# A change to a kernel

A Trainium2 kernel in raw Bass. Each change is traced through the code before it is run; then its result is given, and at the end why.

## The inputs

From the reference program:

~~~python
kernel_name = 'mk_conv_preact_d2_conv_nchw64_25e247'
~~~

The reference program's inputs, by name, type and shape:

~~~text
x: float32 [16, 64, 112, 112]
L0_conv_conv_w: float32 [4, 64, 64, 3, 3]
L0_conv_att_w1: float32 [16, 64]
L0_conv_att_w2: float32 [4, 16]
L1_conv_w1: float32 [2, 4, 16, 16]
L1_conv_w2: float32 [2, 4, 16, 16]
L1_conv_b1: float32 [2, 4, 16]
L1_conv_b2: float32 [2, 4, 16]
~~~

## The kernel

This version passes the check below. Parts that the changes do not touch are left out, as marked.

~~~python
import concourse.bass as bass
from concourse import mybir
from contextlib import ExitStack
import numpy as np
B, C, H, W = 16, 64, 112, 112
NEXP = 4
HID = 16
HW = H * W
PC = 32
UNITS = C // PC
HALF = H // 2
GROUP_N = 2 * HW
WP = W + 2
ROWS = 8
NCONV = H // ROWS
TAPS = 9 * C
NS1 = PC // 2
JG = 2
NG = W // (4 * JG)
NB = 3
ZW = NB * H
# ... lines 22 to 29 left out
RB = NB * 64
S5 = 5.0
EPS = 1e-5
def _constants():
# ... lines 34 to 51 left out
    def split(m):
        hi = m.astype(np.float16)
        return hi, (m - hi.astype(np.float64)).astype(np.float16)
# ... lines 55 to 75 left out
    uc, v = np.zeros((64, H), np.float32), np.zeros((64, EG, W), np.float16)
# ... lines 77 to 82 left out
    c["b2u"], c["b2v"] = uc, v.reshape(64, EG * W)
# ... lines 84 to 86 left out
    c["m1s"] = np.concatenate([np.repeat(np.repeat(m1[hp].reshape(2, 4), PC, 0), PC, 1) for hp in (0, 1)], 1)
# ... lines 88 to 92 left out
    ch = np.arange(128) % C
    c["selg"] = ((ch[:, None] // 2 == ch[None] // 2) / 4.0).astype(np.float32)
    c["selc"] = ((ch[:, None] == ch[None]) / 2.0).astype(np.float32)
    c["diag"] = (ch[:, None] == np.arange(C)[None]).astype(np.float32)
    pg = (np.arange(UNITS)[None] * PC + (np.arange(128) % PC)[:, None]) // 2
    c["pick"] = (pg[:, :, None] == np.arange(C // 2)).astype(np.float32).reshape(128, UNITS * C // 2)
    p32 = np.arange(C)[:, None]
# ... lines 100 to 104 left out
def dynconv_dtcwt_kernel(nc, A, out):
# ... lines 106 to 108 left out
    with ctx:
        def sb(name, shape, dt):
            return ctx.enter_context(nc.sbuf_tensor(name, shape, dt))
        loads = ("colf", "rowf", "lowf", "icol", "ilh", "ihh", "b2u", "b2v", "m1s", "m2s", "selg", "selc", "diag",
                 "pick", "gsel", "half", "b1", "b2", "aw1", "aw2", "cw")
# ... lines 114 to 116 left out
        b2U = sb("b2U", [64, C // EG, H], fp16)
        ones16 = sb("ones16", [128, 128], fp16)
        ones32 = sb("ones32", [W, 128], fp32)
# ... lines 120 to 122 left out
        x1 = sb("x1", [W, 2, H, C], fp16)
        T = sb("T", [H, 2, 2, W, PC], fp16)
        Y2 = sb("Y2", [128, 2, 2, W, PC], fp16)
        Y1 = sb("Y1", [128, 2, W, PC], fp16)
        zt = sb("zt", [128, JG, ZW], fp32)
        Z = sb("Z", [128, 2, 2, JG, ZW], fp16)
        rt = sb("rt", [128, 2 * JG, NB, HALF], fp32)
        R = sb("R", [128, 2, 2, 2 * JG, RB], fp16)
        lt = sb("lt", [H, RG, H], fp32)
        RP = sb("RP", [H, 2, PC // 2, H], fp16)
        ib = sb("ib", [W, 2 * EG * 2 * H], fp32)
        I = ib[:].bitcast(fp16).rearrange("p (s a c l h) -> p s a c l h", s=2, a=2, c=EG, l=2)
        sq = ib[:, 0:2 * ROWS * C].rearrange("p (s n) -> p s n", s=2)
        acc = ib[:, 2 * ROWS * C:3 * ROWS * C]
        O = sb("O", [H, 2, EG, W], fp32)
# ... lines 138 to 140 left out
        sm = sb("sm", [128, 32], fp32)
        gst = sb("gst", [128, 2, C // 2], fp32)
        gcol = sb("gcol", [128, 8, UNITS], fp32)
        junk = sb("junk", [128, C // 2], fp32)
        crow = sb("crow", [128, C], fp32)
        scol = sb("scol", [128, 4, UNITS], fp32)
        m0d = sb("m0d", [C, C], fp32)
        gd = sb("gd", [C, 2, C // 2], fp32)
        hb = k["m2s"][0:HID, :]
        MEAN, EX2, GM, GE2, CM, VAR, RS, POOL, SD = (sm[:, i:i + 1] for i in range(9))
        LOG, MX, NMX, SUM, RSUM, EXPD, AW = (sm[:, 10:14], sm[:, 14:15], sm[:, 15:16], sm[:, 16:17], sm[:, 17:18],
                                             sm[:, 20:24], sm[:, 24:28])
        TM = sm[:, 9:10]
# ... lines 154 to 160 stand in the diff
        xc_in = [ctx.enter_context(nc.semaphore(f"xc_in{s}")) for s in range(2)]
        xs_in = [ctx.enter_context(nc.semaphore(f"xs_in{s}")) for s in range(2)]
        o_out = [ctx.enter_context(nc.semaphore(f"o_out{s}")) for s in range(2)]
        block = ctx.enter_context(nc.Block())
        def bands(slot, part):
            return R[:, slot, part, :, :].rearrange("p j (b n) -> p j b n", b=NB)[:, :, :, 0:HALF]
        xin = A["x"].rearrange("b c (f n) -> b f c n", f=2)
# ... lines 168 to 177 stand in the diff
                    body(t * unroll + (first + o), o, t)
        @block.sync
        def _(sp):
            def load_chunk(n, q):
                for f in range(2):
                    c0 = (q % NCH) * CK
                    sp.dma_start(xc[64 * f:64 * f + 64, q % 2, :],
                                 xin[bass.ds(n, 1), f, :, c0:c0 + CK].rearrange("a c n -> (a c) n"))\
# ... lines 186 to 208 left out
            def store(n, u, p):
                def one(e, o, t):
                    sp.wait_ge(S["o_ready"], u * NE + e + 1)
                    sp.dma_start(outv[bass.ds(n, 1), :, bass.ds(e * EG + p * PC, EG), :].rearrange("a h c w -> (a h) c w"),
                                 O[:, o % 2, :, :]).then_inc(o_out[o % 2], 16)
                pairs(sp, 0, NE, one)
# ... lines 215 to 218 left out
            sp.dma_start(zt[:, :, :].rearrange("p a b -> p (a b)")[:, 0:512], A["m1raw"]).then_inc(S["consts_in"], 16)
# ... lines 220 to 233 left out
        def _(pe):
            mm = nc.tensor.matmul
            HI_LO = ((0, 0), (0, 1), (1, 0))
            def x1_channel(part, ch):
# ... lines 238 to 251 stand in the diff
                       start=first and part == 0, stop=last and part == 1, skip_group_check=True)
            def conv_bank(kk, slot):
                n, last = 0, 6 * (ROWS + 2) - 1
                for row in range(ROWS + 2):
                    lo, hi = max(row - 2, 0), min(row, ROWS - 1)
                    for dx in range(3):
                        w0 = (dx * 3 + lo - (row - 2)) * C
                        for part in range(2):
                            i = mm(PS[0:W, 6 + slot, lo * C:(hi + 1) * C],
                                   xs[:, bass.ds(kk * ROWS + row, 1), dx:dx + W].rearrange("p a w -> p (a w)"),
                                   w16[:, part, w0:w0 + (hi - lo + 1) * C], start=(n == 0), stop=(n == last),
                                   skip_group_check=True)
                            n += 1
                i.then_inc(S["conv_done"], 1)
            def column_step(u, p, s, bank, depth):
                if depth:
                    pe.wait_ge(S["t_hi"], u * NS1 + (s + 1 - depth))
                    pe.wait_ge(S["t_lo"], u * NS1 + (s + 1 - depth))
                for j in range(2):
                    a = 224 * j
                    ch = s * 2 + (p * PC + j)
                    mm(PS[0:H, bank, a:a + 224], x1_channel(0, ch), k["colf"][:, 0:224], start=True, stop=False,
                       skip_group_check=True)
                    mm(PS[0:H, bank, a:a + 224], x1_channel(1, ch), k["colf"][:, 0:224], start=False, stop=False,
                       skip_group_check=True)
# ... lines 277 to 290 stand in the diff
                    mm(o[:, 112:336], st[1][0], f[:, 0:224], start=True, stop=False, skip_group_check=True)
                    mm(o[:, 112:336], st[1][1], f[:, 0:224], start=False, stop=False, skip_group_check=True)
                    i = mm(o[:, 224:336], st[1][0], f[:, 224:336], start=False, stop=True, skip_group_check=True)
                i.then_inc(S["s2_done"], 1)
            def mix1(u, p, g, slot, reuse):
                pe.wait_ge(S["z_hi"], u * NG + g + 1)
                if reuse:
                    pe.wait_ge(S["r_full"], u * NG + g)
                for n, (dpart, wpart, hp) in enumerate((d, w, q) for d, w in HI_LO for q in range(2)):
                    if n == 4:
                        pe.wait_ge(S["z_lo"], u * NG + g + 1)
                    for jj in range(2):
                        r = slice(64 * jj, 64 * jj + 64)
# ... lines 304 to 310 stand in the diff
                    pe.wait_ge(S["y_lo"], u * NG + g)
                for parts in (HI_LO[:2], HI_LO[2:]):
# ... lines 313 to 326 stand in the diff
                i.then_inc(S["m2_done"], 1)
            def rows_low(u, e):
                if e >= 2:
                    pe.wait_ge(S["i_hi"], u * NE + e - 1)
                    pe.wait_ge(S["i_lo"], u * NE + e - 1)
                for c in range(EG):
                    a, ch = 224 * (c % 2), e * EG + c
                    for n, (dpart, f) in enumerate(HI_LO):
                        mm(PS[0:W, I_BANKS[e % 2] + c // 2, a:a + 112], T[:, dpart, 0, :, ch], RP[:, f, ch // 2, :],
                           start=(c % 2 == 0 and n == 0), stop=False, skip_group_check=True)
            def rows_high(u, e):
                for c in range(EG):
                    a, ch, bank = 224 * (c % 2), e * EG + c, I_BANKS[e % 2] + c // 2
                    lo, hi = PS[0:W, bank, a:a + 112], PS[0:W, bank, a + 112:a + 224]
                    for dpart in range(2):
                        mm(lo, Y1[:, dpart, :, ch], k["ilh"][:], start=False, stop=False, skip_group_check=True)
                    n = 0
                    for hp in range(2):
                        for dpart, f in HI_LO:
                            n += 1
                            i = mm(hi, Y2[:, dpart, hp, :, ch], k["ihh"][:, f * 224 + hp * 112:f * 224 + hp * 112 + 112],
                                   start=False, stop=(n == 6 and c % 2 == 1), skip_group_check=True)
                i.then_inc(S["i1_done"], 1)
            def cols_residual(u, p, e):
                if e >= 2:
                    pe.wait_ge(S["o_ready"], u * NE + e - 1)
                bank = F_BANKS[e % 2]
                mm(PS[0:H, bank, 0:EG * W], b2U[:, p * NE + e, :], k["b2v"][:], start=True, stop=False,
                   skip_group_check=True)
                for c in range(EG):
                    for dpart in range(2):
                        mm(PS[0:H, bank, 112 * c:112 * c + 112], x1[:, dpart, :, p * PC + e * EG + c],
                           k["icol"][:, 336:448], start=False, stop=False, skip_group_check=True)
            def cols_bands(u, e):
                pe.wait_ge(S["i_hi"], u * NE + e + 1)
                pe.wait_ge(S["i_lo"], u * NE + e + 1)
                for c in range(EG):
                    for dpart, band, f in ((0, 0, 0), (0, 0, 112), (1, 0, 0), (0, 1, 224), (1, 1, 224)):
                        i = mm(PS[0:H, F_BANKS[e % 2], 112 * c:112 * c + 112], I[:, e % 2, dpart, c, band, :],
                               k["icol"][:, f:f + 112], start=False,
                               stop=(band == 1 and dpart == 1 and c == EG - 1), skip_group_check=True)
                i.then_inc(S["f_done"], 1)
            def mixing(u, p, early, between):
# ... lines 370 to 402 stand in the diff
                small()
                for e in range(NE - 1):
                    if e >= 1:
# ... lines 406 to 421 stand in the diff
            attention_hidden(0)
            attention_logits(0)
            with pe.Fori(0, B) as b:
                u0, u1 = b * UNITS, b * UNITS + 1
                pe.wait_ge(S["a_chain"], (b + 1) * A_LINKS)
# ... lines 427 to 430 left out
                pe.wait_ge(S["x1_lo"], b * NCONV + 1)
                channel_sums(0, first=True)
                def conv(kk, o, t):
                    conv_bank(kk, o)
                    pe.wait_ge(S["x1_lo"], b * NCONV + kk)
                    channel_sums(kk - 1)
                pairs(pe, 2, NCONV, conv)
                pe.wait_ge(S["m0_diag"], b + 1)
# ... lines 439 to 470 stand in the diff
            def t_hi(u, s, bank):
# ... lines 472 to 484 stand in the diff
                if reuse:
                    act.wait_ge(S["r_lo"], u * NG + g)
# ... lines 487 to 498 stand in the diff
                    .then_inc(S["rp_hi"], 1)
            def i_hi(u, e):
                act.wait_ge(S["i1_done"], u * NE + e + 1)
                if e >= 2:
                    act.wait_ge(S["f_done"], u * NE + e - 1)
                copy(I[:, e % 2, 0, :, :, :].rearrange("p (a c) l h -> p a (c l h)", a=2),
                     PS[0:W, I_BANKS[e % 2]:I_BANKS[e % 2] + 2, 0:448])\
                    .then_inc(S["i_hi"], 1)
            def ring_hi(nn, q, slot, xslot, stacked):
                act.wait_ge(S["chunk_norm"], nn * NCH + q + 1)
                if stacked is not None:
                    act.wait_ge(xs_in[slot], (nn * XS_CHUNKS[slot] + stacked) * 64)
                copy(xring[:, slot, 0, :, 1:1 + W], xc[:, xslot, :].rearrange("p (r w) -> p r w", r=CH))\
# ... lines 512 to 518 stand in the diff
                    ring_hi(nn, 0, 0, 1, None)
                def step(g, o, t):
# ... lines 521 to 527 stand in the diff
                        ring_hi(nn, t * 2 + 1 + e, 1 - e, e, t + e)
# ... lines 529 to 543 stand in the diff
            def expo(nn):
                act.wait_ge(S["a_chain"], nn * A_LINKS + A_LOGITS)
                nc.scalar.activation(EXPD, LOG, ACT.Exp, bias=NMX, accum_out=SUM).then_inc(S["expd"], 1)
            for q in range(NCH):
                ring_hi(0, q, q % 2, (q + 1) % 2, q // 2 if q >= 2 else None)
            expo(0)
# ... lines 550 to 556 stand in the diff
                mixing(u0, 0, b + 1)
                inverse(u0, 0, lambda: None)
                mixing(u1, 1, b + 1)
                inverse(u1, 1, lambda: expo(b + 1))
        @block.vector
        def _(dve):
            v = nc.vector
            def tt(o, a, b_, op):
                return v.tensor_tensor(o, a, b_, op)
            def chain(name, per, nn):
                state = [0]
                def link(build):
                    if state[0]:
                        dve.wait_ge(S[name], nn * per + state[0])
                    state[0] += 1
                    build().then_inc(S[name], 1)
                def last():
# ... lines 574 to 576 left out
                link.last, link.state = last, state
                return link
            def measure(nn, g, slot, half, count):
                if half == 0:
                    dve.wait_ge(xc_in[slot], (nn * NCH + count) * 32)
                v.bn_stats(bst[:, bass.ds(g, 1), :].rearrange("p a n -> p (a n)"),
                           xc[:, slot, half * (CK // 2):(half + 1) * (CK // 2)]).then_inc(S["bst_done"], 1)
            def normalise(nn, slot, count):
                dve.wait_ge(xc_in[slot], (nn * NCH + count) * 32)
                v.tensor_scalar(xc[:, slot, :], xc[:, slot, :], GM, RS, ALU.subtract, ALU.mult)\
                    .then_inc(S["chunk_norm"], 1)
            def moments(nn, link):
                dve.wait_ge(S["bst_done"], (nn + 1) * 2 * NCH)
                dve.nop(nofuse=True)
                link(lambda: v.bn_aggr(sm[:, 0:2], bst[:, :, :].rearrange("p a n -> p (a n)")))
# ... lines 592 to 598 stand in the diff
            def pooled(nn, link):
                dve.wait_ge(S["pow0"], nn + 1)
                link(lambda: tt(SD, VAR, RS, ALU.mult))
# ... lines 602 to 611 stand in the diff
                dve.wait_ge(S["expd"], nn + 1)
                mid = wc[:, 4 * C:5 * C]
                ops = [lambda: v.reciprocal(RSUM, SUM), lambda: v.tensor_scalar(AW, EXPD, RSUM, None, ALU.mult),
                       lambda: v.tensor_scalar(wc[:], k["cw"][:, 0:TAPS], AW[:, 0:1], None, ALU.mult)]
                ops += [lambda e=e: v.scalar_tensor_tensor(wc[:], k["cw"][:, e * TAPS:(e + 1) * TAPS], AW[:, e:e + 1],
                                                           wc[:], ALU.mult, ALU.add) for e in range(1, NEXP)]
                ops += [lambda: v.scalar_tensor_tensor(mid, k["diag"][:], SD, mid, ALU.mult, ALU.add),
                        lambda: v.tensor_copy(w16[:, 0, :], wc[:]),
                        lambda: tt(w16[:, 1, :], wc[:], w16[:, 0, :], ALU.subtract)]
# ... lines 621 to 623 left out
            def gn1_steps(b, link):
                MU, SQ, VR, RSTD, SHIFT = (gcol[:, i, :] for i in range(5))
                dve.wait_ge(S["sumsq_done"], b + 1)
                ops = [lambda i=i: v.tensor_reduce(gst[:, i, :], PS[:, i, :].rearrange("p (r g c) -> p g r c", r=ROWS, c=2),
# ... lines 628 to 632 left out
                ops += [lambda: tt(VR, MU, MU, ALU.mult),
                        lambda: tt(VR, SQ, VR, ALU.subtract),
# ... lines 635 to 641 left out
                dve.wait_ge(S["pow1"], b + 1)
                link(lambda: tt(SHIFT, MU, RSTD, ALU.mult))
                link(lambda: v.tensor_scalar_mul(scol[:, 0, :], RSTD, 1.0 / (S5 * S5)))
                yield
                link(lambda: v.tensor_scalar_mul(scol[:, 1, :], SHIFT, -SUMS["mix"]))
                link(lambda: v.tensor_scalar_mul(scol[:, 2, :], SHIFT, -SUMS["hh"]))
# ... lines 648 to 650 left out
                for i, col in enumerate((RSTD, SHIFT)):
                    link(lambda: tt(gd[:, i, :].rearrange("p (u g) -> p u g", u=UNITS), sel,
                                    col[0:C, :].unsqueeze(2).to_broadcast([C, UNITS, PC // 2]), ALU.mult))
                assert link.state[0] == G_ROWS
                yield
            def gn1_rows(b, link):
                dve.wait_ge(S["scale_row"], b + 1)
                link(lambda: v.tensor_copy(gst[:, :, :].rearrange("p a g -> p (a g)"), PS[:, 5, C:2 * C]))
# ... lines 659 to 666 stand in the diff
            def t_lo(u, s, bank):
                dve.wait_ge(S["t_hi"], u * NS1 + s + 1)
                hi, lo = (T[:, i, :, :, bass.ds(s * 2, 2)].rearrange("p l w c -> p c (l w)") for i in range(2))
                tt(lo, PS[0:H, bank, 0:448].rearrange("p (c n) -> p c n", c=2), hi, ALU.subtract).then_inc(S["t_lo"], 1)
            def z_split(u, g, slot, reuse=True):
                dve.wait_ge(S["z_full"], u * NG + g + 1)
                if reuse:
                    dve.wait_ge(S["m1_done"], u * NG + g - 1)
                v.tensor_copy(Z[:, slot, 0, :, :], zt[:, :, :]).then_inc(S["z_hi"], 1)
                dve.wait_ge(S["z_hi"], u * NG + g + 1)
                tt(Z[:, slot, 1, :, :], zt[:, :, :], Z[:, slot, 0, :, :], ALU.subtract).then_inc(S["z_lo"], 1)
            def r_hi(u, g, slot, reuse=True):
                dve.wait_ge(S["r_full"], u * NG + g + 1)
# ... lines 680 to 693 stand in the diff
                g0 = r * RG + p * (PC // 2)
                tt(lt[:], k["lowf"][:].unsqueeze(1).to_broadcast([H, RG, H]),
                   gst[0:H, 0, bass.ds(g0, RG)].unsqueeze(2).to_broadcast([H, RG, H]), ALU.mult)\
                    .then_inc(S["rp_full"], 1)
            def i_lo(u, e):
                dve.wait_ge(S["i_hi"], u * NE + e + 1)
                hi, lo = (I[:, e % 2, i, :, :, :].rearrange("p (a c) l h -> p a (c l h)", a=2) for i in range(2))
                tt(lo, PS[0:W, I_BANKS[e % 2]:I_BANKS[e % 2] + 2, 0:448], hi, ALU.subtract).then_inc(S["i_lo"], 1)
            def output(u, p, e):
# ... lines 703 to 705 left out
                v.scalar_tensor_tensor(O[:, e % 2, :, :],
                                       PS[0:H, F_BANKS[e % 2], 0:EG * W].rearrange("p (c w) -> p c w", c=EG),
                                       1.0 / (S5 * S5), crow[0:H, c0:c0 + EG].unsqueeze(2).to_broadcast([H, EG, W]),
                                       ALU.mult, ALU.add).then_inc(S["o_ready"], 1)
            def mixing(u, p, nn, before_scales, between):
# ... lines 711 to 721 left out
                def step(g, o, t, reuse=True):
                    z_split(u, g, o % 2)
                    r_hi(u, g - 1, (o + 1) % 2, reuse)
                    y_lo(u, g - 2)
# ... lines 726 to 734 left out
                between()
                pairs(dve, 2, NG, step, unroll=4, skip=1)
                r_hi(u, NG - 1, 1)
# ... lines 738 to 753 stand in the diff
                if p == 0:
                    z_split(u + 1, 0, 0, False)
                output(u, p, NE - 1)
                small(NE - 1)
# ... lines 758 to 760 left out
            v.memset(R[:, 0, :, :, :].rearrange("p b c d -> p (b c d)"), 0.0)
            v.memset(R[:, 1, :, :, :].rearrange("p b c d -> p (b c d)"), 0.0).then_inc(S["pads"], 1)
# ... lines 763 to 768 left out
            raw = zt[:, :, :].rearrange("p a b -> p (a b)")
            raw2 = rt[:, :, :, :].rearrange("p a b c -> p (a b c)")
            for p in range(UNITS):
                for hp in range(2):
                    a = (p * 2 + hp) * 128
                    slink(tt(raw[:, a:a + 128], raw[:, a:a + 128], k["m1s"][:, hp * 128:hp * 128 + 128], ALU.mult))
                    slink(v.tensor_copy(m1w[:, p, hp, 0, :], raw[:, a:a + 128]))
                    slink(tt(m1w[:, p, hp, 1, :], raw[:, a:a + 128], m1w[:, p, hp, 0, :], ALU.subtract))
                a = p * 128
                slink(tt(raw2[:, a:a + 128], raw2[:, a:a + 128], k["m2s"][:], ALU.mult))
                slink(v.tensor_copy(m2w[:, p, 0, :], raw2[:, a:a + 128]))
                slink(tt(m2w[:, p, 1, :], raw2[:, a:a + 128], m2w[:, p, 0, :], ALU.subtract))
            for g in range(C // EG):
# ... lines 782 to 784 left out
                slink(tt(raw2[32:64, 256:368], wc[32:64, 0:H], b2U[32:64, g, :], ALU.subtract))
                slink(v.tensor_copy(b2U[32:64, g, :], raw2[32:64, 256:368]))
            assert n_setup[0] == N_SETUP
            def setup_attention(link):
# ... lines 789 to 794 left out
                logits(0, link)
                for _ in kernel_steps(0, link):
                    pass
                link.last()
            for g in range(2 * NCH):
                q = g // 2
                measure(0, g, q % 2, g % 2, q // 2 + 1)
            setup_attention(chain("a_chain", A_LINKS, 0))
# ... lines 803 to 814 stand in the diff
                link = chain("a_chain", A_LINKS, nn)
                def rows():
                    gn1_rows(b, glink)
                    glink.last()
                mixing(u0, 0, nn, rows, lambda: None)
                moments(nn, link)
                def small0(e):
                    if e == -1:
                        variance(nn, link)
                    if e == 5:
                        pooled(nn, link)
                inverse(u0, 0, small0)
                mixing(u1, 1, nn, lambda: None, lambda: hidden(nn, link))
                steps = [None]
                def small1(e):
                    if e == -1:
                        logits(nn, link)
# ... lines 832 to 836 left out
                inverse(u1, 1, small1)
                for _ in steps[0]:
                    pass
                link.last()
        @block.gpsimd
        def _(pool):
            v = nc.gpsimd
            def conv(b, kk, slot, first=False):
                pool.wait_ge(S["sq_done"], b * NCONV + kk + 1)
                if first:
                    v.tensor_copy(acc, sq[:, slot, :]).then_inc(S["acc_done"], 1)
                else:
                    pool.wait_ge(S["acc_done"], b * NCONV + kk)
                    v.tensor_tensor(acc, acc, sq[:, slot, :], ALU.add).then_inc(S["acc_done"], 1)
# ... lines 851 to 853 left out
            def r_lo(u, g, slot):
                pool.wait_ge(S["r_hi"], u * NG + g + 1)
                v.tensor_tensor(bands(slot, 1), rt[:, :, :, :], bands(slot, 0), ALU.subtract).then_inc(S["r_lo"], 1)
            def ring_lo(nn, q, slot, xslot):
                pool.wait_ge(S["chunk_hi"], nn * NCH + q + 1)
                v.tensor_tensor(xring[:, slot, 1, :, 1:1 + W], xc[:, xslot, :].rearrange("p (r w) -> p r w", r=CH),
                                xring[:, slot, 0, :, 1:1 + W], ALU.subtract).then_inc(S["chunk_lo"], 1)
            def rp_lo(u, r):
                pool.wait_ge(S["rp_hi"], u * NR + r + 1)
                o = bass.ds(r * RG, RG)
                v.tensor_tensor(RP[:, 1, o, :].rearrange("p g h -> p (g h)"), lt[:].rearrange("p g h -> p (g h)"),
                                RP[:, 0, o, :].rearrange("p g h -> p (g h)"), ALU.subtract).then_inc(S["rp_lo"], 1)
            def mixing(u, p, nn):
                r_lo(u, 0, 0)
                rp_lo(u, 0)
                if p == 1:
# ... lines 870 to 876 stand in the diff
                        ring_lo(nn, t * 2 + 1 + e, 1 - e, e)
                pairs(pool, 2, NG, step, unroll=4)
            v.memset(xs[:, :, :].rearrange("p r w -> p (r w)"), 0.0).then_inc(S["pads"], 1)
            power("pow0", "a_chain", A_VARIANCE, RS, VAR, k["half"][:])
            for q in range(NCH):
                ring_lo(0, q, q % 2, (q + 1) % 2)
            with pool.Fori(0, B) as b:
                conv(b, 0, 0, True)
                conv(b, 1, 1)
                pairs(pool, 2, NCONV, lambda kk, o, t: conv(b, kk, o))
                power("pow1", "g_chain", b * G_LINKS + G_POW, gcol[:, 3, :], gcol[:, 2, :],
                      k["half"][:].to_broadcast([128, UNITS]))
                for p in range(UNITS):
                    u = b * UNITS + p
                    mixing(u, p, b + 1)
                    if p == 0:
                        power("pow0", "a_chain", (b + 1) * A_LINKS + A_VARIANCE, RS, VAR, k["half"][:])
def _layout(a):
# ... lines 895 to 897 left out
    d["x"] = np.ascontiguousarray(x).reshape(B, C, HW)
    t = cw.transpose(2, 0, 4, 3, 1)[:, :, :, ::-1, :].reshape(C, NEXP * TAPS)
    d["cw"] = np.concatenate([t, t], 0)
    d["aw1"], d["aw2"] = a["L0_conv_att_w1"].T, a["L0_conv_att_w2"].T
# ... lines 902 to 913 left out
    d["b1"] = np.stack([np.tile(b1.reshape(2, C)[:, u * PC:(u + 1) * PC].reshape(-1), 2) for u in range(UNITS)], 1)
    bb = b2.reshape(2, C // EG, EG)
    d["b2"] = np.stack([bb[q % 2, :, cc] for _ in range(4) for cc in range(EG) for q in range(4)], 0)
    return {n: np.ascontiguousarray(v) for n, v in d.items()}
def kernel(**inputs):
# ... lines 919 to 924 left out
    out = nc.dram_tensor("out", (B, C, H, W), mybir.dt.float32, kind="ExternalOutput").ap()
# ... lines 926 to 928 left out
~~~

## The check

Each version is built for the chip and then run in the instruction-level simulator with its race detector on. The run must end, and the outputs must be finite and agree with the reference within bounds. A version can fail by a data race, a semaphore race, a deadlock, NaN or inf, wrong values, a read of memory that it has not written, or a refusal by the build. The simulator fills memory that was never written with NaN and refuses most reads of bytes that still belong to an earlier tile.

## Change 1, to the kernel above

~~~diff
--- before.py
+++ after.py
@@ -154,7 +154,7 @@
         PS = ctx.enter_context(nc.psum_tensor("PS", [128, 8, 512], fp32))
         names = """consts_in bst_done pads setup_chain chunk_norm chunk_hi chunk_lo
             a_chain groups pow0 att1 logits expd
-            conv_done x1_lo sq_done acc_done sumsq_done m0_diag g_chain pow1 scale_row
+            conv_done x1_lo sq_done acc_done x1_last sumsq_done m0_diag g_chain pow1 scale_row
             s1_done t_hi t_lo s2_done z_full z_hi z_lo m1_done r_full r_hi r_lo m2_done y2_hi y_hi y_lo
             rp_full rp_hi rp_lo i1_done i_hi i_lo f_done o_ready""".split()
         S = {n: ctx.enter_context(nc.semaphore(n)) for n in names}
@@ -168,10 +168,13 @@
         outv = out.rearrange("b c h w -> b h c w")
         A_MOMENTS, A_VARIANCE, A_POOLED, A_HIDDEN, A_LOGITS, A_LINKS = 2, 6, 8, 9, 12, 21
         G_POW, G_SCALES, G_ROWS, G_LINKS, N_SETUP = 9, 13, 15, 17, UNITS * 9 + (C // EG) * 4
-        S1_BANKS, I_BANKS, F_BANKS = (2, 3, 6, 7), (0, 2), (5, 4)
+        S1_BANKS, I_BANKS, F_BANKS = (2, 3, 6, 7), (0, 2), (4, 5)
+        NEXT_BANKS = (7, 6)
+        Y_BANKS, Y_LAST = (4, 7), (5, 6)
+        Z_BANKS, Z_SECOND = 0, 6
         XS_CHUNKS = (NCH - NCH // 2, NCH // 2)
         def next_steps(e):
-            return range(1, 4) if e == 0 else range(2 * e + 2, 2 * e + 4)
+            return range(max(2 * e + 1 + (e > 1), 1), 2 * e + 4 - (e == 0))
         def pairs(eng, first, last, body, unroll=2, skip=0):
             with eng.Fori(skip, (last - first) // unroll) as t:
                 for o in range(unroll):
@@ -238,14 +241,14 @@
                 return x1[:, part, :, bass.ds(ch, 1)].rearrange("p h c -> p (h c)")
             def group_moments(nn):
                 pe.wait_ge(S["a_chain"], nn * A_LINKS + A_MOMENTS)
-                mm(PS[:, 6, 0:2], k["selg"][:], sm[:, 0:2], start=True, stop=True)
-                mm(PS[:, 6, 2:3], k["selc"][:], sm[:, 0:1], start=True, stop=True).then_inc(S["groups"], 1)
+                mm(PS[:, 5, 0:2], k["selg"][:], sm[:, 0:2], start=True, stop=True)
+                mm(PS[:, 5, 2:3], k["selc"][:], sm[:, 0:1], start=True, stop=True).then_inc(S["groups"], 1)
             def attention_hidden(nn):
                 pe.wait_ge(S["a_chain"], nn * A_LINKS + A_POOLED)
-                mm(PS[0:HID, 6, 4:5], k["aw1"][:], POOL[0:C, :], start=True, stop=True).then_inc(S["att1"], 1)
+                mm(PS[0:HID, 5, 4:5], k["aw1"][:], POOL[0:C, :], start=True, stop=True).then_inc(S["att1"], 1)
             def attention_logits(nn):
                 pe.wait_ge(S["a_chain"], nn * A_LINKS + A_HIDDEN)
-                mm(PS[:, 6, 8:8 + NEXP], hb, k["aw2"][:], start=True, stop=True).then_inc(S["logits"], 1)
+                mm(PS[:, 5, 8:8 + NEXP], hb, k["aw2"][:], start=True, stop=True).then_inc(S["logits"], 1)
             def channel_sums(kk, first=False, last=False):
                 for part in range(2):
                     mm(PS[:, 0, :], ones16[0:W, :], x1[:, part, bass.ds(kk * ROWS, ROWS), :],
@@ -277,14 +280,14 @@
                     i = mm(PS[0:H, bank, a + 112:a + 224], x1_channel(0, ch), k["colf"][:, 224:336], start=False,
                            stop=True, skip_group_check=True)
                 i.then_inc(S["s1_done"], 1)
-            def row_step(u, g, reuse):
-                if reuse:
-                    pe.wait_ge(S["z_full"], u * NG + g)
+            def row_step(u, g, used=None, banks=Z_BANKS):
+                if used is not None:
+                    pe.wait_ge(S["z_full"], u * NG + used)
                 f = k["rowf"]
                 for jp in range(JG):
                     st = [[T[:, part, lh, bass.ds(g * (4 * JG) + 4 * jp, 4), :].rearrange("p a c -> p (a c)")
                            for part in range(2)] for lh in range(2)]
-                    o = PS[:, jp, :]
+                    o = PS[:, banks + jp, :]
                     mm(o[:, 0:112], st[0][0], f[:, 112:224], start=True, stop=False)
                     mm(o[:, 0:112], st[0][0], f[:, 224:336], start=False, stop=False)
                     mm(o[:, 0:112], st[0][1], f[:, 112:224], start=False, stop=True)
@@ -304,7 +307,7 @@
                         mv = Z[r, slot, dpart, :, :].rearrange("p j (b q i) -> p j b q i", b=NB, q=2)[:, :, :, hp, :]
                         i = mm(PS[:, 2 + jj, 0:JG * RW], m1w[r, p, hp, wpart, :], mv, start=(n == 0), stop=(n == 5))
                 i.then_inc(S["m1_done"], 1)
-            def mix2(u, p, g, slot, reuse):
+            def mix2(u, p, g, slot, reuse, banks=Y_BANKS):
                 pe.wait_ge(S["r_hi"], u * NG + g + 1)
                 if reuse:
                     pe.wait_ge(S["y_hi"], u * NG + g)
@@ -313,14 +316,14 @@
                     if parts[0][0]:
                         pe.wait_ge(S["r_lo"], u * NG + g + 1)
                     for jj in range(2 * JG):
-                        o2 = PS[:, 4, :].rearrange("p (q n) -> p q n", q=2)[:, :, 64 * jj:64 * jj + 64]
+                        o2 = PS[:, banks[0], :].rearrange("p (q n) -> p q n", q=2)[:, :, 64 * jj:64 * jj + 64]
                         for dpart, wpart in parts:
                             mm(o2, R[:, slot, dpart, jj, 64:192], m2w[:, p, wpart, :],
                                start=(jj == 0 and dpart + wpart == 0), stop=(jj == 2 * JG - 1 and dpart == 1),
                                skip_group_check=True)
                         for dpart, wpart in parts:
                             for hp in range(2):
-                                i = mm(PS[64 * hp:64 * hp + 64, 7, 64 * jj:64 * jj + 64], R[:, slot, dpart, jj, 0:64],
+                                i = mm(PS[64 * hp:64 * hp + 64, banks[1], 64 * jj:64 * jj + 64], R[:, slot, dpart, jj, 0:64],
                                        m2w[:, p, wpart, 64 * hp:64 * hp + 64],
                                        start=(jj == 0 and dpart + wpart == 0), stop=(jj == 2 * JG - 1 and dpart == 1),
                                        skip_group_check=True)
@@ -370,33 +373,35 @@
                 if p == 0:
                     pe.wait_ge(S["t_hi"], (u + 1) * NS1)
                     pe.wait_ge(S["t_lo"], (u + 1) * NS1)
-                    row_step(u, 0, False)
-                row_step(u, 1, True)
+                    row_step(u, 0)
+                row_step(u, 1, banks=Z_SECOND)
                 mix1(u, p, 0, 0, False)
                 early()
-                row_step(u, 2, True)
+                row_step(u, 2, 1)
                 mix1(u, p, 1, 1, True)
                 mix2(u, p, 0, 0, False)
-                row_step(u, 3, True)
+                row_step(u, 3, 3)
                 mix1(u, p, 2, 0, True)
                 mix2(u, p, 1, 1, True)
                 between()
                 def step(g, o, t):
-                    row_step(u, g, True)
+                    row_step(u, g, g)
                     mix1(u, p, g - 1, (o + 1) % 2, True)
                     mix2(u, p, g - 2, o, True)
                 pairs(pe, 4, NG, step)
                 mix1(u, p, NG - 1, 1, True)
                 pe.wait_ge(S["rp_hi"], (u + 1) * NR)
                 pe.wait_ge(S["rp_lo"], (u + 1) * NR)
+                rows_low(u, 0)
+                mix2(u, p, NG - 2, 0, True)
+                mix2(u, p, NG - 1, 1, False, Y_LAST)
+                rows_low(u, 1)
+                pe.wait_ge(S["y_hi"], u * NG + NG - 1)
+                pe.wait_ge(S["y_lo"], u * NG + NG - 1)
                 cols_residual(u, p, 0)
-                mix2(u, p, NG - 2, 0, True)
-                rows_low(u, 0)
-                mix2(u, p, NG - 1, 1, True)
-                rows_low(u, 1)
                 if p == 0:
-                    column_step(u + 1, 1, 0, 6, 0)
-            def inverse(u, p, small, before_columns=None):
+                    column_step(u + 1, 1, 0, NEXT_BANKS[0], 0)
+            def inverse(u, p, small, small_read):
                 pe.wait_ge(S["y_hi"], (u + 1) * NG)
                 pe.wait_ge(S["y_lo"], (u + 1) * NG)
                 rows_high(u, 0)
@@ -406,16 +411,16 @@
                         rows_low(u, e + 1)
                     if p == 0:
                         for s in next_steps(e):
-                            if s == 2:
-                                before_columns()
-                            column_step(u + 1, 1, s, 6 + s % 2, 2 if s >= 2 else 0)
+                            column_step(u + 1, 1, s, NEXT_BANKS[s % 2], 2 if s >= 2 else 0)
                     rows_high(u, e + 1)
+                    cols_bands(u, e)
+                    if e == 0:
+                        small_read()
                     cols_residual(u, p, e + 1)
-                    cols_bands(u, e)
                 if p == 0:
                     pe.wait_ge(S["t_hi"], (u + 2) * NS1)
                     pe.wait_ge(S["t_lo"], (u + 2) * NS1)
-                    row_step(u + 1, 0, False)
+                    row_step(u + 1, 0)
                 cols_bands(u, NE - 1)
             pe.wait_ge(S["setup_chain"], N_SETUP)
             group_moments(0)
@@ -439,32 +444,30 @@
                 mm(PS[:, 5, 0:C], ones32[0:C, :], m0d[:], start=True, stop=True)
                 pe.wait_ge(S["x1_lo"], (b + 1) * NCONV)
                 channel_sums(NCONV - 1, last=True)
-                for s in range(2):
+                for s in range(4):
                     column_step(u0, 0, s, S1_BANKS[s], 0)
                 pe.wait_ge(S["acc_done"], (b + 1) * NCONV)
                 mm(PS[:, 1, :], ones32[:], acc, start=True, stop=True).then_inc(S["sumsq_done"], 1)
-                for s in range(2, 4):
-                    column_step(u0, 0, s, S1_BANKS[s], 0)
                 pairs(pe, 4, NS1, lambda s, o, t: column_step(u0, 0, s, S1_BANKS[o], 4), unroll=4)
                 def scale_row():
                     pe.wait_ge(S["g_chain"], b * G_LINKS + G_ROWS)
                     mm(PS[:, 5, C:2 * C], ones32[0:C, :], gd[:, :, :].rearrange("p a g -> p (a g)"), start=True,
                        stop=True).then_inc(S["scale_row"], 1)
                 mixing(u0, 0, scale_row, lambda: None)
-                def small0():
-                    pe.wait_ge(S["t_hi"], u1 * NS1 + 1)
-                    pe.wait_ge(S["t_lo"], u1 * NS1 + 1)
-                    group_moments(b + 1)
-                inverse(u0, 0, small0,
+                inverse(u0, 0, lambda: group_moments(b + 1),
                         lambda: pe.wait_ge(S["a_chain"], (b + 1) * A_LINKS + A_MOMENTS + 1))
                 mixing(u1, 1, lambda: None, lambda: attention_hidden(b + 1))
-                inverse(u1, 1, lambda: attention_logits(b + 1))
+                inverse(u1, 1, lambda: attention_logits(b + 1),
+                        lambda: pe.wait_ge(S["a_chain"], (b + 1) * A_LINKS + A_HIDDEN + 1))
         @block.scalar
         def _(act):
             copy = nc.scalar.copy
-            def conv(b, kk, slot, reuse):
+            def conv(b, kk, slot, reuse, last=False):
                 act.wait_ge(S["conv_done"], b * NCONV + kk + 1)
-                copy(x1[:, 0, bass.ds(kk * ROWS, ROWS), :].rearrange("p r c -> p (r c)"), PS[0:W, 6 + slot, :])
+                hi = copy(x1[:, 0, bass.ds(kk * ROWS, ROWS), :].rearrange("p r c -> p (r c)"), PS[0:W, 6 + slot, :])
+                if last:
+                    hi.then_inc(S["x1_last"], 1)
+                    act.wait_ge(S["x1_lo"], (b + 1) * NCONV)
                 if reuse:
                     act.wait_ge(S["acc_done"], b * NCONV + kk - 1)
                 nc.scalar.activation(sq[:, slot, :], PS[0:W, 6 + slot, :], ACT.Square).then_inc(S["sq_done"], 1)
@@ -472,13 +475,13 @@
                 act.wait_ge(S["s1_done"], u * NS1 + s + 1)
                 copy(T[:, 0, :, :, bass.ds(s * 2, 2)].rearrange("p l w c -> p c (l w)"),
                      PS[0:H, bank, 0:448].rearrange("p (c n) -> p c n", c=2)).then_inc(S["t_hi"], 1)
-            def z_full(u, p, g, reuse=True):
+            def z_full(u, p, g, reuse=True, banks=Z_BANKS):
                 act.wait_ge(S["s2_done"], u * NG + g + 1)
                 if reuse:
                     act.wait_ge(S["z_lo"], u * NG + g)
-                nc.scalar.activation(zt[:, :, 0:224], PS[:, 0:2, 0:224], ACT.Identity, bias=scol[:, 1, p:p + 1],
+                nc.scalar.activation(zt[:, :, 0:224], PS[:, banks:banks + 2, 0:224], ACT.Identity, bias=scol[:, 1, p:p + 1],
                                      scale=scol[:, 0, p:p + 1])
-                nc.scalar.activation(zt[:, :, 224:336], PS[:, 0:2, 224:336], ACT.Identity, bias=scol[:, 2, p:p + 1],
+                nc.scalar.activation(zt[:, :, 224:336], PS[:, banks:banks + 2, 224:336], ACT.Identity, bias=scol[:, 2, p:p + 1],
                                      scale=scol[:, 0, p:p + 1]).then_inc(S["z_full"], 1)
             def r_full(u, p, g, reuse=True):
                 act.wait_ge(S["m1_done"], u * NG + g + 1)
@@ -487,12 +490,12 @@
                 nc.scalar.activation(rt[:, :, :, :].rearrange("p (j q) b i -> p q j (b i)", j=JG),
                                      PS[:, 2:4, 0:JG * RW].rearrange("p q (j n) -> p q j n", j=JG), ACT.Relu,
                                      bias=k["b1"][:, p:p + 1]).then_inc(S["r_full"], 1)
-            def y_hi(u, g):
+            def y_hi(u, g, banks=Y_BANKS):
                 act.wait_ge(S["m2_done"], u * NG + g + 1)
                 w = bass.ds(g * (4 * JG), 4 * JG)
                 copy(Y2[:, 0, :, w, :].rearrange("p q w c -> p q (w c)"),
-                     PS[:, 4, :].rearrange("p (q n) -> p q n", q=2)).then_inc(S["y2_hi"], 1)
-                copy(Y1[:, 0, w, :].rearrange("p w c -> p (w c)"), PS[:, 7, 0:256]).then_inc(S["y_hi"], 1)
+                     PS[:, banks[0], :].rearrange("p (q n) -> p q n", q=2)).then_inc(S["y2_hi"], 1)
+                copy(Y1[:, 0, w, :].rearrange("p w c -> p (w c)"), PS[:, banks[1], 0:256]).then_inc(S["y_hi"], 1)
             def rp_hi(u, r):
                 act.wait_ge(S["rp_full"], u * NR + r + 1)
                 copy(RP[:, 0, bass.ds(r * RG, RG), :].rearrange("p g h -> p (g h)"), lt[:].rearrange("p g h -> p (g h)"))\
@@ -512,7 +515,7 @@
                     .then_inc(S["chunk_hi"], 1)
             def mixing(u, p, nn):
                 z_full(u, p, 0, False)
-                z_full(u, p, 1)
+                z_full(u, p, 1, banks=Z_SECOND)
                 r_full(u, p, 0, False)
                 rp_hi(u, 0)
                 if p == 1:
@@ -521,7 +524,7 @@
                     z_full(u, p, g)
                     r_full(u, p, g - 1)
                     y_hi(u, g - 2)
-                    if o == 0:
+                    if o == 1:
                         rp_hi(u, t + 1)
                     if p == 1 and o % 2 == 1:
                         e = o // 2
@@ -529,15 +532,15 @@
                 pairs(act, 2, NG, step, unroll=4)
                 r_full(u, p, NG - 1)
                 y_hi(u, NG - 2)
-                y_hi(u, NG - 1)
+                y_hi(u, NG - 1, Y_LAST)
                 if p == 0:
-                    t_hi(u + 1, 0, 6)
+                    t_hi(u + 1, 0, NEXT_BANKS[0])
             def inverse(u, p, small):
                 i_hi(u, 0)
                 for e in range(NE - 1):
                     if p == 0:
                         for s in next_steps(e):
-                            t_hi(u + 1, s, 6 + s % 2)
+                            t_hi(u + 1, s, NEXT_BANKS[s % 2])
                     i_hi(u, e + 1)
                     if e == 0:
                         small()
@@ -550,7 +553,9 @@
             with act.Fori(0, B) as b:
                 conv(b, 0, 0, False)
                 conv(b, 1, 1, False)
-                pairs(act, 2, NCONV, lambda kk, o, t: conv(b, kk, o, True))
+                pairs(act, 2, NCONV - 2, lambda kk, o, t: conv(b, kk, o, True))
+                conv(b, NCONV - 2, 0, True)
+                conv(b, NCONV - 1, 1, True, True)
                 u0, u1 = b * UNITS, b * UNITS + 1
                 pairs(act, 0, NS1, lambda s, o, t: t_hi(u0, s, S1_BANKS[o]), unroll=4)
                 act.wait_ge(S["g_chain"], b * G_LINKS + G_SCALES)
@@ -592,7 +597,7 @@
                 link(lambda: v.scalar_tensor_tensor(EX2, MEAN, MEAN, EX2, ALU.mult, ALU.add))
             def variance(nn, link):
                 dve.wait_ge(S["groups"], nn + 1)
-                link(lambda: v.tensor_copy(sm[:, 2:5], PS[:, 6, 0:3]))
+                link(lambda: v.tensor_copy(sm[:, 2:5], PS[:, 5, 0:3]))
                 link(lambda: v.scalar_tensor_tensor(TM, GM, GM, GE2, ALU.mult, ALU.subtract))
                 link(lambda: v.tensor_scalar(TM, TM, -1.0, 0.0, ALU.mult, ALU.max))
                 link(lambda: v.tensor_scalar_add(VAR, TM, EPS))
@@ -602,10 +607,10 @@
                 link(lambda: v.tensor_scalar(POOL, CM, GM, RS, ALU.subtract, ALU.mult))
             def hidden(nn, link):
                 dve.wait_ge(S["att1"], nn + 1)
-                link(lambda: v.tensor_scalar(hb, PS[0:HID, 6, 4:5].to_broadcast([HID, 128]), 0.0, None, ALU.max))
+                link(lambda: v.tensor_scalar(hb, PS[0:HID, 5, 4:5].to_broadcast([HID, 128]), 0.0, None, ALU.max))
             def logits(nn, link):
                 dve.wait_ge(S["logits"], nn + 1)
-                link(lambda: v.tensor_copy(LOG, PS[:, 6, 8:8 + NEXP]))
+                link(lambda: v.tensor_copy(LOG, PS[:, 5, 8:8 + NEXP]))
                 link(lambda: v.reduce_max(MX, LOG, AX.X))
                 link(lambda: v.tensor_scalar_mul(NMX, MX, -1.0))
             def kernel_steps(nn, link):
@@ -659,8 +664,11 @@
                 link(lambda: v.scalar_tensor_tensor(crow[:].rearrange("p (g c) -> p g c", c=2),
                                                     gst[:, 1, :].unsqueeze(2).to_broadcast([128, C // 2, 2]), -SUMS["low"],
                                                     PS[:, 5, 0:C].rearrange("p (g c) -> p g c", c=2), ALU.mult, ALU.add))
-            def conv(b, kk, slot):
-                dve.wait_ge(S["sq_done"], b * NCONV + kk + 1)
+            def conv(b, kk, slot, last=False):
+                if last:
+                    dve.wait_ge(S["x1_last"], b + 1)
+                else:
+                    dve.wait_ge(S["sq_done"], b * NCONV + kk + 1)
                 r = bass.ds(kk * ROWS, ROWS)
                 tt(x1[:, 1, r, :].rearrange("p r c -> p (r c)"), PS[0:W, 6 + slot, :],
                    x1[:, 0, r, :].rearrange("p r c -> p (r c)"), ALU.subtract).then_inc(S["x1_lo"], 1)
@@ -680,14 +688,14 @@
                 if reuse:
                     dve.wait_ge(S["m2_done"], u * NG + g - 1)
                 v.tensor_copy(bands(slot, 0), rt[:, :, :, :]).then_inc(S["r_hi"], 1)
-            def y_lo(u, g):
+            def y_lo(u, g, banks=Y_BANKS):
                 dve.wait_ge(S["y2_hi"], u * NG + g + 1)
                 w = bass.ds(g * (4 * JG), 4 * JG)
                 hi, lo = (Y2[:, i, :, w, :].rearrange("p q w c -> p q (w c)") for i in range(2))
-                tt(lo, PS[:, 4, :].rearrange("p (q n) -> p q n", q=2), hi, ALU.subtract)
+                tt(lo, PS[:, banks[0], :].rearrange("p (q n) -> p q n", q=2), hi, ALU.subtract)
                 dve.wait_ge(S["y_hi"], u * NG + g + 1)
                 hi, lo = (Y1[:, i, w, :].rearrange("p w c -> p (w c)") for i in range(2))
-                tt(lo, PS[:, 7, 0:256], hi, ALU.subtract).then_inc(S["y_lo"], 1)
+                tt(lo, PS[:, banks[1], 0:256], hi, ALU.subtract).then_inc(S["y_lo"], 1)
             def rp_full(u, p, r, reuse=True):
                 if reuse:
                     dve.wait_ge(S["rp_lo"], u * NR + r)
@@ -738,16 +746,16 @@
                 dve.wait_ge(S["r_hi"], (u + 1) * NG)
                 tt(bands(1, 1), rt[:, :, :, :], bands(1, 0), ALU.subtract).then_inc(S["r_lo"], 1)
                 y_lo(u, NG - 2)
-                y_lo(u, NG - 1)
+                y_lo(u, NG - 1, Y_LAST)
                 if p == 0:
-                    t_lo(u + 1, 0, 6)
+                    t_lo(u + 1, 0, NEXT_BANKS[0])
             def inverse(u, p, small):
                 i_lo(u, 0)
                 small(-1)
                 for e in range(NE - 1):
                     if p == 0:
                         for s in next_steps(e):
-                            t_lo(u + 1, s, 6 + s % 2)
+                            t_lo(u + 1, s, NEXT_BANKS[s % 2])
                     i_lo(u, e + 1)
                     output(u, p, e)
                     small(e)
@@ -803,12 +811,14 @@
             with dve.Fori(0, B) as b:
                 u0, u1, nn = b * UNITS, b * UNITS + 1, b + 1
                 v.tensor_scalar(m0d[:], k["diag"][0:C, :], GM[0:C, :], None, ALU.mult).then_inc(S["m0_diag"], 1)
-                pairs(dve, 0, NCONV, lambda kk, o, t: conv(b, kk, o))
+                pairs(dve, 0, NCONV - 2, lambda kk, o, t: conv(b, kk, o))
+                conv(b, NCONV - 2, 0)
+                conv(b, NCONV - 1, 1, True)
                 glink = chain("g_chain", G_LINKS, b)
                 gn1 = gn1_steps(b, glink)
                 for s in range(NS1):
                     t_lo(u0, s, S1_BANKS[s % 4])
-                    if s >= 2:
+                    if s >= 3:
                         next(gn1, None)
                 for _ in gn1:
                     pass
@@ -870,7 +880,7 @@
                     ring_lo(nn, 0, 0, 1)
                 def step(g, o, t):
                     r_lo(u, g - 1, (o + 1) % 2)
-                    if o == 0:
+                    if o == 1:
                         rp_lo(u, t + 1)
                     if p == 1 and o % 2 == 1:
                         e = o // 2
~~~

### Trace

1. Hunks in order.
 - Semaphore `x1_last` is added.
 - `F_BANKS` becomes (4, 5). `NEXT_BANKS` (7, 6), `Y_BANKS` (4, 7), `Y_LAST` (5, 6) and `Z_SECOND` 6 are new, and `next_steps` changes.
 - The PE small matmuls move from bank 6 to bank 5.
 - `row_step` takes `used` and `banks`; `mix2` takes `banks`.
 - `mixing` gets new arguments at the start and is reordered at the end. `inverse` gains `small_read`, and `cols_bands(u, e)` comes before `cols_residual(u, p, e + 1)`.
 - The u0 head issues four column steps (banks 2, 3, 6, 7) before the `acc_done` wait.
 - ACT `conv` gains `last`. `z_full`, `y_hi` and `t_hi` take the new banks, and `rp_hi` moves to o == 1.
 - DVE `conv` gains `last`. The small reads move to bank 5, `y_lo` and `t_lo` take the new banks, and gn1 stepping starts at s >= 3.
 - Pool `rp_lo` moves to o == 1.

2. `next_steps`: e=0 gives range(1, 3) = 1, 2. e=1 gives range(3, 6) = 3, 4, 5. e=2 gives range(6, 8). With NE = 8 (EG = 4 follows from `EG * W` fitting a bank), e=6 gives 14, 15. All of 1..15 appear once, and PE, ACT and DVE share the function. Banks alternate 6, 7, and depth 2 waits for `t_hi` and `t_lo` of step s-2, which used the same bank. That is consistent.

3. `row_step(u, 1, banks=Z_SECOND)` writes banks 6 and 7 with no wait of its own. Are those banks free? At p=0 the preceding lines wait `t_hi` and `t_lo` to (u+1)*16, covering the u0 column steps. At p=1 the previous `inverse` waited (u+2)*16 of the earlier unit before its `row_step(u + 1, 0)`. `row_step(u, 2, 1)` reuses banks 0, 1 after `z_full` of g=0; `row_step(u, 3, 3)` waits for g=2; the loop waits `used=g`, meaning g-1 is done. `mix2(u, p, 0, ...)` writes bank 7, last read by `z_full` of g=1, and `mix1(u, p, 1, ...)` has already waited `z_hi` for g=1, which follows that read. Closed.

4. End of `mixing`: `rows_low(u, 0)` writes banks 0, 1; `mix1(NG-1)` waited `z_hi` of 14, so z is read. `mix2(NG-2)` waits `y_hi` and, by `y_lo`, u*14+12. `mix2(NG-1)` writes banks 5 and 6 without a y wait. Bank 5 was last read by `gn1_rows` (u0) or `hidden` (u1), both on DVE ahead of the `r_hi` this matmul awaits; bank 6 was read by `z_full` of g=1. `rows_low(u, 1)` on banks 2, 3 follows `r_hi` of 14, hence `r_full`. Bank 4 for `cols_residual(u, p, 0)` and bank 7 for the next column step follow the waits `y_hi`, `y_lo` >= u*14+13. All are ordered.

5. `inverse` and bank 5: `small()` writes after `y_hi`, `y_lo` reach (u+1)*14, so `Y_LAST` bank 5 has been read. `small_read` at e=0 waits a_chain for A_MOMENTS + 1 = 3, the `variance` copy out of bank 5, or A_HIDDEN + 1 = 10, the `logits` copy. DVE runs both at `small(-1)`, before `output(u, p, 0)`. `cols_bands(u, 0)` needs only `i_hi`, `i_lo` of e=0, which precede it. No cycle appears, and `cols_residual(u, p, 1)` starts after the copy.

6. Across images: `output` of e=7 now reads bank 5, and the `m0_diag` matmul writes bank 5 next. PE waits `S["m0_diag"]`, incremented by DVE behind that output in its FIFO, and the a_chain wait at the top comes even earlier. Closed.

7. The conv tail. ACT: `hi.then_inc(S["x1_last"], 1)`, then `act.wait_ge(S["x1_lo"], (b + 1) * NCONV)`, then `acc_done` >= b*14+12, then `activation(sq[:, slot, :], PS[0:W, 6 + slot, :], ACT.Square)`. For kk=13, slot=1, the bank is 7. DVE `conv(b, 13, 1, True)` waits `x1_last` >= b+1, reads bank 7 and increments `x1_lo` to (b+1)*14. Is there a deadlock? DVE needs only the ACT copy, and ACT then needs only DVE and Pool's kk=11. None. The DVE and ACT reads of bank 7 are serialised.

8. What does `x1_lo` = (b+1)*14 now tell PE? Earlier, DVE waited `sq_done` for every kk, so `x1_lo` at its last value implied that the Square was finished. For kk=13 this is inverted: the Square begins only after `x1_lo` reaches that value. For kk=12 DVE still waits `sq_done` >= b*14+13, so bank 6 is covered.

9. PE after `pe.wait_ge(S["x1_lo"], (b + 1) * NCONV)`: `channel_sums(13, last=True)` writes bank 0; `for s in range(4): column_step(u0, 0, s, S1_BANKS[s], 0)` writes banks 2, 3, 6, 7. With depth 0, the `if depth:` waits are skipped. So s=3 writes `PS[0:H, 7, 0:448]` with the `x1_lo` wait as the last relevant gate. Does anything else order it after the Square of bank 7? `acc_done` >= (b+1)*14, which follows `sq_done` of 14, comes after the loop; formerly it stood before s=2 and s=3. The `m0_diag` wait concerns the DVE start of the image. The a_chain wait at the top is for the previous image's chain. `channel_sums` sits on the same `x1_lo` gate, and its printed body is matmuls on bank 0. No printed wait closes it.

10. The finding: the ACT Square reads bank 7, partitions 0..111, and the PE column step s=3 writes the same bytes; both are released by the same `x1_lo` value. The Trainium skill's PSUM page says the hardware neither arbitrates nor stalls when TensorE writes and ScalarE reads one bank and quadrant, so a semaphore must guard it. PE has two channel sums and three column steps to issue first, which is only a delay; the Square also waits on `acc_done` from Pool and may start later still.

11. Remaining places. gn1 starting at s=3 leaves `t_lo` of 0..3 ahead of the `sumsq_done` wait, and PE issues those four first, so no cycle results. `rp_hi` and `rp_lo` at o == 1 cover r = 1..3 on both engines; the DVE lines placing `rp_full` are left out. Bank 1 for the sum of squares follows `acc_done`. Operands keep legal engines and sizes.

12. Forecast: the bank rotation in mixing and inverse holds. The single fault is the unordered pair on bank 7 at the first image, the Square of conv row block 13 against column step 3. The race detector should report it first, before any wrong value shows.

Verdict before the run: it fails with a data race (chance of passing: 7 in 100).

### Result

The version failed with a data race.

~~~text
PsumBankConflict: PSUM bank conflict (core 0): PE WRITE(PS) and the earlier Activation READ(PS) both use PSUM bank 7, partitions 0-31, and nothing orders them: the earlier instruction is Activation instruction #36 and engine PE is only synchronized with Activation instructions through #35.
Prior Instruction I-4039 : ACT Activation wait:S[acc_done]>=R[Activation_tmp_4036] out=[dt.float32@ib_set+512:[[1792, 112], [1, 512]]] in=[dt.float32@PS_set+3584:[[4096, 112], [1, 512]], 0, 1, 0] func=ActivationFunctionType.Square  update:S[sq_done]++1
Current Instruction I-1176 :  PE Matmult out=[dt.float32@PS_set+3584:[[4096, 112], [1, 224]]] in=[dt.float16@k_colf_set:[[336, 112], [1, 224]], dt.float16@x1_set+6:[[14336, 112], [64, 112]]] start_tensor_calc=True stop_tensor_calc=False tile_size=(128, 128) tile_position=(0, 0) 
~~~

## Why change 1 failed

Another version passed the same check. Against the failing version:

~~~diff
--- before.py
+++ after.py
@@ -168,7 +168,7 @@
         outv = out.rearrange("b c h w -> b h c w")
         A_MOMENTS, A_VARIANCE, A_POOLED, A_HIDDEN, A_LOGITS, A_LINKS = 2, 6, 8, 9, 12, 21
         G_POW, G_SCALES, G_ROWS, G_LINKS, N_SETUP = 9, 13, 15, 17, UNITS * 9 + (C // EG) * 4
-        S1_BANKS, I_BANKS, F_BANKS = (2, 3, 6, 7), (0, 2), (4, 5)
+        S1_BANKS, I_BANKS, F_BANKS = (2, 3, 4, 6), (0, 2), (4, 5)
         NEXT_BANKS = (7, 6)
         Y_BANKS, Y_LAST = (4, 7), (5, 6)
         Z_BANKS, Z_SECOND = 0, 6
~~~

On ACT, `conv(b, NCONV - 1, 1, True, True)` copies bank 7 and increments `x1_last`. It then waits `x1_lo` >= (b+1)*14, waits `acc_done`, and only then runs the Square on `PS[0:W, 6 + slot, :]`, bank 7. DVE now waits `x1_last`, not `sq_done`, for that block, so the last `x1_lo` no longer implies that the Square is done. PE passes the same `x1_lo` value and issues `for s in range(4)` before its `acc_done` wait. With depth 0 and `S1_BANKS[3]` = 7, step 3 writes bank 7.

The message names this pair. I-4039 is the Square at PS+3584 = 7*512. I-1176 writes the same offset with x1 at +6, channel 6 = 3*2. PE is ordered with Activation only through #35.

The repair, `S1_BANKS` = (2, 3, 4, 6), gives step 3 bank 6. Its Square (block 12) precedes the `sq_done` wait of DVE `conv(b, NCONV - 2, 0)`. Bank 4 was last read by an earlier `output`, which precedes `m0_diag` on DVE. Bank 7 is next written after `t_hi` waits that follow the Square on ACT. This is a cure.

The PSUM page says hardware does not arbitrate a TensorE write against a ScalarE read in one bank and quadrant, so a chip overlap would be harmful (not run).

The trace in hindsight. Steps 7 to 10 decided it: block 13's Square follows the `x1_lo` value that releases PE, and column step 3 writes bank 7 before `acc_done`. Recounted: `next_steps` gives 1, 2, then 3, 4, 5, then pairs up to 14, 15; the Square's wait is b*14+12; the link counts are 3 and 10.

Step 4 took the order of `gn1_rows` before the awaited `r_hi` from DVE `mixing`, where the call of `before_scales` stands in left-out lines. Step 11 left the placing of `rp_full` open for the same reason. The passing version keeps both orders, so its pass shows that the check accepts them; it settles nothing about a chip.

To carry over. When a reader of a PSUM bank is moved behind a semaphore that another engine already uses as its gate for that bank, recheck what the gate still implies, and trace each write that moved ahead of the later wait.
